# A change to a kernel

A Trainium2 kernel in raw Bass. Each change is traced through the code before it is run; then its result is given, and at the end why.

## The inputs

From the reference program:

~~~python
kernel_name = 'mk_adj_preln_d4_adj_r2_dc1f47'
~~~

The reference program's inputs, by name, type and shape:

~~~text
x: float32 [16, 512, 256]
adj: float32 [16, 512, 512]
L0_gnn_W1: float32 [512, 256]
L0_gnn_b1: float32 [512]
L0_gnn_gamma: float32 [512]
L0_gnn_beta: float32 [512]
L0_gnn_W2: float32 [256, 512]
L0_gnn_b2: float32 [256]
L1_gnn_Wv: float32 [256, 256]
L1_gnn_bv: float32 [256]
L1_gnn_aw: float32 [512, 1]
L1_gnn_ab: float32 [1]
L1_gnn_Wk: float32 [3, 256, 256]
L1_gnn_bk: float32 [3, 256]
L2_gnn_Wp: float32 [8, 256, 32]
L2_gnn_bp: float32 [8, 32]
L2_gnn_C: float32 [8, 32, 32]
L3_gnn_kernel: float32 [256, 256]
~~~

## The kernel

This version passes the check below. Parts that the changes do not touch are left out, as marked.

~~~python
from contextlib import ExitStack
import concourse.bass as bass
from concourse import mybir
F32 = mybir.dt.float32
F32R = mybir.dt.float32r
ALU = mybir.AluOpType
ACT = mybir.ActivationFunctionType
P = 128
EPS = 1e-5
SLOPE = 0.2
class Signal:
    def __init__(self, sem, per, step=1):
        self.sem, self.per, self.step = sem, per, step
    def after(self, g, k, ago=0):
        return g.turn * (self.per * self.step) + (k - (g.delay + ago) * self.per) * self.step
class Chain(Signal):
    def begin(self):
        self.n = 0
    def link(self, instruction):
        self.n += 1
        instruction.then_inc(self.sem, 1)
    def end(self):
        assert self.n == self.per, (self.n, self.per)
class Graph:
    def __init__(self, turn, delay):
        self.turn, self.delay = turn, delay
    def index(self):
        return self.turn - self.delay
    def exists(self, graphs):
        return not isinstance(self.turn, int) or 0 <= self.index() < graphs
def seen(g, ago):
    return not isinstance(g.turn, int) or g.index() >= ago
def run_turn(b, graphs, steps):
    for delay, step, *which in steps:
        g = Graph(b, delay)
        if g.exists(graphs):
            step(g, *which)
def graph_layers(nc, x, adj, adjT, W1T, b1, gamma, beta, W2T, b2, WvT, bv, aw, ab, Wk, bk, Wp, bp, CT, K3, out):
    G, N, D = x.shape
    NT, DT = N // P, D // P
    DH = W1T.shape[1]
    HT_ = DH // P
    HEADS = 2 * 4
    KH = D // HEADS
    UNITS = 2 * NT
    assert NT == 4 and DT == 2 and KH == 32 and DH == 512
    with ExitStack() as ctx:
        def sb(name, shape, dt=F32):
            return ctx.enter_context(nc.sbuf_tensor(name, shape, dt))
        def sem(name):
            return ctx.enter_context(nc.semaphore(name))
# ... lines 52 to 54 left out
        rows = sb("rows", [P, NT, N])
# ... lines 56 to 58 left out
        hf = sb("hf", [P, NT, D])
# ... lines 60 to 65 left out
        xp_n = sb("xp_n", [P, NT, D])
# ... lines 67 to 71 left out
        y_part = att[:, 1, 0:2].rearrange("p t (u d) -> p (t u) d", d=D)
        xh_t = sb("xh_t", [P, 2, N])
        exp_s = lambda i: hf[:, 2 * (i % 2):2 * (i % 2) + 2].rearrange("p t d -> p (t d)")
        w1 = sb("w1", [P, 2, DT, DH], F32R)
        w2 = sb("w2", [P, 2, HT_, D], F32R)
        wk = sb("wk", [P, 2, DT, 2 * D], F32R)
        wq = sb("wq", [P, 2, DT, D], F32R)
        v1 = sb("v1", [P, 2, DT, P], F32R)
        wp = sb("wp", [P, 2, DT, D], F32R)
        k3 = sb("k3", [P, 2, DT, D], F32R)
        ct = sb("ct", [P, DT, P])
        sel = sb("sel", [P, P], F32R)
        rowb = sb("rowb", [P, 2, D], F32R)
        b1_bc = sb("b1_bc", [P, DH])
        b2_bc = sb("b2_bc", [P, D])
        v2_bc = sb("v2_bc", [P, D])
        ident = sb("ident", [P, P])
        prm = sb("prm", [P, 24])
        gam_c, bet_c, bp_c = prm[:, 0:4], prm[:, 4:8], prm[:, 8:10]
        aw_c, bv_c, ab_c, bva = prm[:, 10:14], prm[:, 14:16], prm[:, 16:17], prm[:, 17:19]
        cst, asum = prm[:, 19:20], prm[:, 20:22]
        mhalf = sb("mhalf", [P, 4])
        cnt = sb("cnt", [P, NT])
        be = sb("be", [P, NT])
        dsum = sb("dsum", [P, NT])
        dmax = sb("dmax", [P, NT])
        dn = sb("dn", [P, NT])
        si = sb("si", [P, 2, NT])
        rs = sb("rs", [P, NT])
        bns_f = sb("bns_f", [P, NT, 6])
        mean_f = sb("mean_f", [P, 3, NT])
        tmp_f = sb("tmp_f", [P, 2, NT])
        var_f = sb("var_f", [P, 3, NT])
        rstd_f = sb("rstd_f", [P, 3, NT])
# ... lines 106 to 109 left out
        rstd_b = sb("rstd_b", [P, 2, NT])
        msum = sb("msum", [P, NT])
        mask = sb("mask", [P, NT])
        ring_f = [ctx.enter_context(nc.psum_tensor(f"ring_f{i}", [P, N], F32)) for i in range(3)]
        ring_b = [ctx.enter_context(nc.psum_tensor(f"ring_b{i}", [P, 2, N], F32)) for i in range(2)]
        pv_acc = ctx.enter_context(nc.psum_tensor("pv_acc", [P, N], F32))
        T_M, T_U, T_CONV, T_ZT, T_XW, T_M2, T_Y, T_HT, T_SJ, T_Q, T_TT, T_R, T_X2 = (
            0, 2, 4, 8, 12, 14, 16, 18, 20, 21, 25, 29, 31)
        FRONT_TILES = 33
        H_M, H_U, H_ZT, H_XW, H_M2, H_HT, H_Q, H_TT, H_R = 0, 2, 4, 8, 10, 12, 14, 18, 22
        B_HT, B_XP, B_XC, B_XN, B_S, B_OT, B_TT, B_O = 0, 1, 2, 3, 4, 20, 21, 22
        BACK_TILES = 23
        def back_bank(tile):
            return (tile + (tile >= B_OT)) % 2
        def drained_at(tile):
            return tile + 1 if tile < T_SJ else tile
        def back_drained_at(tile):
            return {B_HT: 1, B_XC: 2, B_OT: 19, B_TT: 20}.get(tile, tile - B_S + 3)
        STACK_LOADS = 3 * 4
        STACK = 3 * KH
# ... lines 130 to 136 left out
        stored = Signal(sem("stored"), 1, 16)
        inc_made = Signal(sem("inc_made"), 2)
        var_made = Signal(sem("var_made"), 3)
        normed = Signal(sem("normed"), 2)
        h_hi_made = Signal(sem("h_hi_made"), 1)
        z_made = Signal(sem("z_made"), NT)
        si_made = Signal(sem("si_made"), 2)
        max_made = Signal(sem("max_made"), NT)
        trans_made = Signal(sem("trans_made"), NT)
        drained = Signal(sem("drained"), FRONT_TILES - 1)
        var_b_made = Signal(sem("var_b_made"), 2)
        normed_b = Signal(sem("normed_b"), 2)
        x_kept = Signal(sem("x_kept"), 1)
        xp_hi_made = Signal(sem("xp_hi_made"), 1)
        mask_made = Signal(sem("mask_made"), 1)
        drained_b = Signal(sem("drained_b"), 20)
        dve_f = Chain(sem("dve_f"), 18)
        dve_b = Chain(sem("dve_b"), 6)
        h_made = Signal(sem("h_made"), 2)
        hi_made = Signal(sem("hi_made"), 24)
        relu_made = Signal(sem("relu_made"), NT)
        exp_made = Signal(sem("exp_made"), NT)
        h_b_made = Signal(sem("h_b_made"), 2)
# ... lines 160 to 169 left out
        full = Signal(sem("full"), FRONT_TILES)
# ... lines 171 to 173 left out
        const_made = sem("const_made")
        set_dve = sem("set_dve")
        set_pe = sem("set_pe")
        set_act = sem("set_act")
        PARAM_LOADS = 20
        SET_FIRST = 25
        SET_DONE = 42
        BE_LINK = 5
        stage, stage2 = att[:].rearrange("p a h n -> p (a h n)"), hb[:].rearrange("p t d -> p (t d)")
        staged = lambda a: a.rearrange("p (t n) -> p t n", t=2)
        weights = ((w1, staged(stage[:, 0:1024])), (wk[:, :, :, 0:D], staged(stage[:, 2048:2560])),
                   (wk[:, :, :, D:2 * D], staged(stage[:, 2560:3072])), (wq, staged(stage[:, 3072:3584])),
                   (wp, staged(stage[:, 3584:4096])), (k3, staged(stage2[:, 0:512])))
        block = ctx.enter_context(nc.Block())
        def all_turns(engine, turn):
            for b in (-1, 0, 1, 2):
                turn(b)
            with engine.Fori(3, G - 1) as b:
                turn(b)
            for b in (G - 1, G, G + 1):
                turn(b)
        @block.sync
        def _(sp):
            nat = lambda a: a.rearrange("(t p) n -> p t n", p=P)
            def load_x(g):
                sp.dma_start(x_in[:], nat(x[g.index()])).then_inc(x_loaded.sem, 16)
            def load_adj(g):
                sp.dma_start(adj_n[:], nat(adj[g.index()])).then_inc(adj_loaded.sem, 16)
            def load_wrow(g):
                sp.dma_start(wrow[:], adj[g.index()][0:1, :].broadcast_to([P, N])).then_inc(wrow_loaded.sem, 16)
            def load_adjt(g):
                sp.dma_start(rows[:], nat(adjT[g.index()])).then_inc(adjt_loaded.sem, 16)
            def load_at(g):
                sp.dma_start(at[:], nat(adjT[g.index()])).then_inc(at_loaded.sem, 16)
# ... lines 208 to 236 left out
            def stack(dst, src, part, group, loaded):
                for h in range(4):
                    sp.dma_start(
                        dst[32 * group:32 * group + 32, h:HEADS:4, :].bitcast(F32),
                        src[32 * h:32 * h + 32, part, :].rearrange("p (t n) -> p t n", t=2).bitcast(F32),
                    ).then_inc(loaded.sem, 16)
# ... lines 243 to 258 left out
            def next_x(g):
                if seen(g, 1):
                    sp.wait_ge(xh_sum.sem, xh_sum.after(g, 1, ago=1))
                    load_x(g)
            def next_wrow(g):
                if seen(g, 1):
                    sp.wait_ge(drained.sem, drained.after(g, drained_at(T_CONV), ago=1))
                    load_wrow(g)
            def next_adj(g):
                if seen(g, 1):
                    sp.wait_ge(trans_made.sem, trans_made.after(g, NT, ago=1))
                    load_adj(g)
            def next_adjt(g):
                if seen(g, 1):
                    sp.wait_ge(full.sem, full.after(g, T_TT + NT, ago=1))
                    load_adjt(g)
            def next_at(g):
                if seen(g, 1):
                    sp.wait_ge(full_b.sem, full_b.after(g, B_TT + 1, ago=1))
                    load_at(g)
            def store(g):
                sp.wait_ge(y_made.sem, y_made.after(g, 1))
                sp.dma_start(nat(out[g.index()]), xb[:]).then_inc(stored.sem, 16)
            def turn(b):
                run_turn(b, G, (
                    (-1, next_x), (-1, next_adjt), (-1, next_wrow), (-1, next_adj), (0, next_at), (1, store),
                    (0, stack_p), (0, stack_c),
                ))
# ... lines 287 to 295 left out
            def rstd(g, k):
                pool.wait_ge(var_made.sem, var_made.after(g, k + 1))
                pool.tensor_tensor(rstd_f[:, k], var_f[:, k], mhalf[:], ALU.pow).then_inc(rstd_made.sem, 1)
            def rstd_back(g, k):
                pool.wait_ge(var_b_made.sem, var_b_made.after(g, k + 1))
                pool.tensor_tensor(rstd_b[:, k], var_b[:, k], mhalf[:], ALU.pow).then_inc(rstd_b_made.sem, 1)
            def f_norm0(g):
                rstd(g, 0)
            def f_h0(g):
                pool.wait_ge(h_hi_made.sem, h_hi_made.after(g, 1))
                pool.tensor_tensor(m1[:, 1], hf[:], m1[:, 0].bitcast(F32), ALU.subtract)\
                    .then_inc(h_lo_made.sem, 1)
# ... lines 308 to 316 left out
            def f_rstd1(g):
                rstd(g, 1)
            def f_rstd2(g):
                rstd(g, 2)
            def k_rstd2(g):
                rstd_back(g, 0)
            def k_rstd3(g):
                rstd_back(g, 1)
            def k_xp(g):
                pool.wait_ge(xp_hi_made.sem, xp_hi_made.after(g, 1))
                pool.tensor_tensor(xp_s[:, 1], att[:, 0, 0:2].rearrange("p t n -> p (t n)"),
                                   xp_s[:, 0].bitcast(F32), ALU.subtract).then_inc(xp_lo_made.sem, 1)
            def k_y(g):
                pool.wait_ge(copied_b.sem, copied_b.after(g, 3))
                pool.tensor_tensor(xb[:], y_part, xb[:], ALU.add).then_inc(y_made.sem, 1)
            def turn(b):
                run_turn(b, G, (
                    (2, k_y), (1, k_xp), (0, f_sum), (0, f_rstd2), (-1, f_norm0), (-1, f_h0), (1, k_rstd3),
                    (0, k_rstd2), (-1, f_rstd1),
                ))
            all_turns(pool, turn)
        @block.scalar
        def _(act):
            def set_up():
                act.wait_ge(par_loaded, 16 * PARAM_LOADS)
                for w, src in weights:
                    act.activation(w[:, 0], src, ACT.Copy).then_inc(set_act, 1)
            def hi(g, tile, dst):
                act.wait_ge(full.sem, full.after(g, tile + 1))
                act.activation(dst, ring_f[tile % 3][:], ACT.Copy).then_inc(hi_made.sem, 1)
            def hi_scaled(g, k, tile, dst_of):
                act.wait_ge(full.sem, full.after(g, tile + 1))
                for i in range(2):
                    t = 2 * k + i
                    ins = act.activation(dst_of(t), ring_f[tile % 3][:, i * D:(i + 1) * D], ACT.Copy,
                                         scale=be[:, t:t + 1])
                ins.then_inc(hi_made.sem, 1)
            def relu_h(g, k):
                act.wait_ge(normed.sem, normed.after(g, k + 1))
                act.activation(hf[:], hf[:], ACT.Relu).then_inc(h_made.sem, 1)
            def f_m(g):
                act.wait_ge(dve_f.sem, dve_f.after(g, BE_LINK))
                for k in range(2):
                    hi_scaled(g, k, T_M + k, lambda t: m2[:, 0, t * D:(t + 1) * D])
            def f_u(g):
                for c in range(2):
                    hi(g, T_U + c, uz[:, 0, c * N:(c + 1) * N])
            def f_conv1(g):
                if not seen(g, 1):
                    set_up()
                for i in range(NT):
                    act.wait_ge(drained.sem, drained.after(g, drained_at(T_CONV + i)))
                    act.activation(rows[:, i], rows[:, i], ACT.Relu).then_inc(relu_made.sem, 1)
            def f_zT(g):
                for k in range(HT_):
                    hi(g, T_ZT + k, uz[:].rearrange("p a n -> p (a n)")[:, k * N:(k + 1) * N])
            def f_xw(g, k):
                hi(g, T_XW + k, m1[:, 0, 2 * k:2 * k + 2].rearrange("p t d -> p (t d)"))
            def f_m2(g):
                for k in range(2):
                    hi_scaled(g, k, T_M2 + k, lambda t: m2[:, 0, t * D:(t + 1) * D])
            def f_hT(g):
                for c in range(2):
                    hi(g, T_HT + c, uz[:, 0, c * N:(c + 1) * N])
            def f_exp(g, i):
                if i == 0:
                    act.wait_ge(si_made.sem, si_made.after(g, 2))
                    act.wait_ge(full.sem, full.after(g, T_SJ + 1))
                act.activation(rows[:, i], ring_f[T_SJ % 3][:], ACT.Exp, bias=si[:, 0, i:i + 1], scale=1.0)
                if i >= 2:
                    act.wait_ge(max_made.sem, max_made.after(g, i - 1))
                act.activation(exp_s(i), ring_f[T_SJ % 3][:], ACT.Exp, bias=si[:, 1, i:i + 1],
                               scale=SLOPE).then_inc(exp_made.sem, 1)
            def f_q(g, i):
                tile = T_Q + i
                act.wait_ge(full.sem, full.after(g, tile + 1))
                act.activation(m1[:, 0, i], ring_f[tile % 3][:, 0:D], ACT.Copy).then_inc(hi_made.sem, 1)
            def f_tt(g):
                for j in range(NT):
                    hi(g, T_TT + j, inc_n[:, j])
            def f_r(g, k):
                hi(g, T_R + k, m2[:, 0, k * 2 * D:(k + 1) * 2 * D])
            pair = lambda tile: ring_b[back_bank(tile)]
            def k_norm2(g):
                act.wait_ge(normed_b.sem, normed_b.after(g, 1))
                act.activation(hb[:], hb[:], ACT.Relu).then_inc(h_b_made.sem, 1)
            def k_hT(g):
                act.wait_ge(full_b.sem, full_b.after(g, B_HT + 1))
                act.activation(xc_s[:, 0], pair(B_HT)[:].rearrange("p t n -> p (t n)"), ACT.Copy)\
                   .then_inc(hi_b_made.sem, 1)
            def k_xp(g):
                act.wait_ge(full_b.sem, full_b.after(g, B_XP + 1))
                for c in range(2):
                    ins = act.activation(att[:, 0, c], pair(B_XP)[:, c], ACT.Identity, bias=bp_c[:, c:c + 1],
                                         scale=1.0)
                ins.then_inc(copied_b.sem, 1)
            def k_xc(g):
                act.wait_ge(full_b.sem, full_b.after(g, B_XC + 1))
                act.activation(xc_s[:, 0], pair(B_XC)[:].rearrange("p t n -> p (t n)"), ACT.Copy)\
                   .then_inc(hi_b_made.sem, 1)
                act.wait_ge(full_b.sem, full_b.after(g, B_XN + 1))
                act.activation(xp_n[:].rearrange("p t d -> p (t d)"), pair(B_XN)[:].rearrange("p t n -> p (t n)"),
                               ACT.Copy).then_inc(copied_b.sem, 1)
            def xh_copy(g, part):
                act.wait_ge(pv_made.sem, pv_made.after(g, 4 * part + 4))
                act.activation(xh_t[:, part], pv_acc[:], ACT.Copy).then_inc(xh_copied.sem, 1)
            def k_unit(g, u):
                for half in range(2):
                    act.wait_ge(drained_b.sem, drained_b.after(g, back_drained_at(B_S + 2 * u + half)))
                    v = att[:, u % 2, 2 * half:2 * half + 2]
                    act.activation(v, v, ACT.Tanh).then_inc(tanh_made.sem, 1)
                if u == 4:
                    xh_copy(g, 0)
            def k_outT(g):
                xh_copy(g, 1)
            def k_norm3(g):
                act.wait_ge(normed_b.sem, normed_b.after(g, 2))
                for i in range(NT):
                    ins = act.activation(hb[:, i], hb[:, i], ACT.Relu, accum_out=msum[:, i:i + 1])
                ins.then_inc(h_b_made.sem, 1)
            def k_ax(g):
                act.wait_ge(full_b.sem, full_b.after(g, B_TT + 1))
                act.activation(stk_c[:, 0:2], pair(B_TT)[:], ACT.Copy).then_inc(hi_b_made.sem, 1)
            def k_out(g):
                act.wait_ge(full_b.sem, full_b.after(g, B_O + 1))
                act.wait_ge(mask_made.sem, mask_made.after(g, 1))
                for i in range(NT):
                    ins = act.activation(y_part[:, i], pair(B_O)[:, i // 2, (i % 2) * D:(i % 2) * D + D], ACT.Relu,
                                         scale=mask[:, i:i + 1])
                ins.then_inc(copied_b.sem, 1)
            def f_h0(g):
                relu_h(g, 0)
            def f_norm1(g):
                relu_h(g, 1)
            def turn(b):
                run_turn(b, G, (
                    (0, f_m), (2, k_ax), (0, f_u), (1, k_norm2), (0, f_conv1), (1, k_hT), (2, k_out), (0, f_zT),
                    (1, k_xp), (0, f_xw, 0), (0, f_xw, 1), (1, k_xc), (0, f_m2), (0, f_norm1), (0, f_hT),
                    (1, k_unit, 0), (0, f_exp, 0), (0, f_q, 0), (1, k_unit, 1), (0, f_exp, 1), (1, k_unit, 2),
                    (0, f_exp, 2), (0, f_exp, 3), (1, k_unit, 3), (1, k_unit, 4), (0, f_q, 1), (0, f_q, 2),
                    (0, f_q, 3), (0, f_tt), (1, k_unit, 5), (1, k_unit, 6), (1, k_unit, 7), (0, f_r, 0), (0, f_r, 1),
                    (-1, f_h0), (1, k_outT), (1, k_norm3),
                ))
            all_turns(act, turn)
        @block.vector
        def _(dve):
            n_set = [0]
            def step(ins, now=False):
                n_set[0] += 1
                ins.then_inc(set_dve, 1)
                if now:
                    dve.wait_ge(set_dve, n_set[0])
            def split(dst_hi, dst_lo, src):
                step(dve.tensor_copy(dst_hi, src), now=True)
                step(dve.tensor_tensor(dst_lo, src, dst_hi.bitcast(F32), ALU.subtract))
            def weight_lo(k):
                w, src = weights[k]
                dve.wait_ge(set_act, k + 1)
                step(dve.tensor_tensor(w[:, 1], src, w[:, 0].bitcast(F32), ALU.subtract))
            def bias_row(k, src, tmp):
                step(dve.tensor_copy(rowb[0:1, k], src[0:1]), now=True)
                step(dve.tensor_copy(tmp[32:33], src[32:33]), now=True)
                step(dve.tensor_tensor(rowb[32:33, k], src[32:33], tmp[32:33].bitcast(F32), ALU.subtract))
            def set_up():
# ... lines 481 to 503 left out
                assert n_set[0] == SET_FIRST, n_set[0]
                dve.wait_ge(set_dve, SET_FIRST)
            def set_up_weights():
                for k in range(1, len(weights)):
                    weight_lo(k)
            def set_up_rest():
                step(dve.tensor_tensor(xh_t[0:64, 0, 0:D], xh_t[0:64, 0, 0:D], xh_t[0:64, 0, D:2 * D], ALU.add), now=True)
                step(dve.tensor_tensor(xh_t[0:64, 0, 0:D], xh_t[0:64, 0, 0:D], xh_t[0:64, 1, 0:D], ALU.add), now=True)
                bias_row(1, xh_t[0:64, 0, 0:D], xc_s[0:64, 0, 0:D])
                for c in range(DT):
                    split(v1[:, 0, c], v1[:, 1, c], ring_b[0][:, 1, c * P:(c + 1) * P])
                step(dve.tensor_copy(v2_bc[:], ring_b[1][:, 0, 0:D]))
                step(dve.tensor_scalar(cst, pv_acc[:, 0:1], ab_c, None, ALU.add), now=True)
                step(dve.tensor_tensor(cst, pv_acc[:, 1:2], cst, ALU.add))
                assert n_set[0] == SET_DONE, n_set[0]
                dve.wait_ge(set_dve, SET_DONE)
            def here(chain, g):
                dve.wait_ge(chain.sem, chain.after(g, chain.n))
            def stats(chain, g, src, width, bns, mean, var, tmp, ready, given=None):
                if given is None:
                    for i in range(NT):
# ... lines 525 to 537 left out
            def lo(g, k, tile, dst, hi_part):
                dve.wait_ge(hi_made.sem, hi_made.after(g, k + 1))
                dve.tensor_tensor(dst, ring_f[tile % 3][:], hi_part.bitcast(F32), ALU.subtract)\
                   .then_inc(drained.sem, 1)
            def lo_scaled(g, k, h, tile, dst_of, hi_of):
                dve.wait_ge(hi_made.sem, hi_made.after(g, h + 1))
                for i in range(2):
                    t = 2 * k + i
                    ins = dve.scalar_tensor_tensor(dst_of(t), ring_f[tile % 3][:, i * D:(i + 1) * D], be[:, t:t + 1],
                                                   hi_of(t).bitcast(F32), ALU.mult, ALU.subtract)
                ins.then_inc(drained.sem, 1)
            def f_H(g):
                dve.wait_ge(adj_loaded.sem, adj_loaded.after(g, 1))
                if seen(g, 1):
                    dve.wait_ge(full.sem, full.after(g, FRONT_TILES, ago=1))
                dve.tensor_scalar(inc_n[:], adj_n[:], 0.0, None, ALU.not_equal).then_inc(inc_made.sem, 1)
# ... lines 554 to 575 left out
            def f_stats0(g):
                dve_f.begin()
                dve.wait_ge(x_loaded.sem, x_loaded.after(g, 1))
                stats(dve_f, g, x_in, D, bns_f, mean_f[:, 0], var_f[:, 0], tmp_f, var_made)
            def f_norm0(g):
                dve.wait_ge(rstd_made.sem, rstd_made.after(g, 1))
                for i in range(NT):
                    ins = dve.tensor_scalar(hf[:, i], x_in[:, i], mean_f[:, 0, i:i + 1], rstd_f[:, 0, i:i + 1],
                                            ALU.subtract, ALU.mult)
                ins.then_inc(normed.sem, 1)
            def f_h0(g):
                dve.wait_ge(h_made.sem, h_made.after(g, 1))
                if seen(g, 1):
                    dve.wait_ge(full.sem, full.after(g, T_R + 2, ago=1))
                dve.tensor_copy(m1[:, 0], hf[:]).then_inc(h_hi_made.sem, 1)
            def f_m(g):
                for k in range(2):
                    lo_scaled(g, k, H_M + k, T_M + k, lambda t: m2[:, 1, t * D:(t + 1) * D],
                              lambda t: m2[:, 0, t * D:(t + 1) * D])
            def f_u(g):
                for c in range(2):
                    lo(g, H_U + c, T_U + c, uz[:, 1, c * N:(c + 1) * N], uz[:, 0, c * N:(c + 1) * N])
            def f_conv1(g):
                def node_stats(i):
                    dve.wait_ge(relu_made.sem, relu_made.after(g, i + 1))
                    return dve.bn_stats(bns_f[:, i], rows[:, i])
# ... lines 602 to 611 left out
            def f_z(g):
                dve.wait_ge(rstd_made.sem, rstd_made.after(g, 2))
                for i in range(NT):
                    dve.tensor_scalar(rows[:, i], rows[:, i], mean_f[:, 1, i:i + 1], rstd_f[:, 1, i:i + 1],
                                      ALU.subtract, ALU.mult).then_inc(z_made.sem, 1)
            def f_zT(g):
                for k in range(HT_):
                    lo(g, H_ZT + k, T_ZT + k, m2[:].rearrange("p a n -> p (a n)")[:, k * N:(k + 1) * N],
                       uz[:].rearrange("p a n -> p (a n)")[:, k * N:(k + 1) * N])
                if not seen(g, 1):
                    set_up_weights()
            def f_xw(g, k):
                v = m1[:, :, 2 * k:2 * k + 2].rearrange("p a t d -> p a (t d)")
                lo(g, H_XW + k, T_XW + k, v[:, 1], v[:, 0])
                if k == 1 and not seen(g, 1):
                    set_up_rest()
            def f_m2(g):
                for k in range(2):
                    lo_scaled(g, k, H_M2 + k, T_M2 + k, lambda t: m2[:, 1, t * D:(t + 1) * D],
                              lambda t: m2[:, 0, t * D:(t + 1) * D])
            def f_y(g):
                dve.wait_ge(xh_sum.sem, xh_sum.after(g, 2))
                for k in range(2):
                    tile = T_Y + k
                    dve.wait_ge(full.sem, full.after(g, tile + 1))
                    for i in range(2):
                        t = 2 * k + i
                        ins = dve.scalar_tensor_tensor(xf[:, t], ring_f[tile % 3][:, i * D:(i + 1) * D],
                                                       dn[:, t:t + 1], xf[:, t], ALU.mult, ALU.add)
                    ins.then_inc(drained.sem, 1)
            def f_stats2(g):
                dve.wait_ge(drained.sem, drained.after(g, drained_at(T_Y + 1)))
                stats(dve_f, g, xf, D, bns_f, mean_f[:, 2], var_f[:, 2], tmp_f, var_made)
            def f_norm1(g):
                dve.wait_ge(rstd_made.sem, rstd_made.after(g, 3))
                for i in range(NT):
                    ins = dve.tensor_scalar(hf[:, i], xf[:, i], mean_f[:, 2, i:i + 1], rstd_f[:, 2, i:i + 1],
                                            ALU.subtract, ALU.mult)
                ins.then_inc(normed.sem, 1)
            def f_hT(g):
                for c in range(2):
                    lo(g, H_HT + c, T_HT + c, uz[:, 1, c * N:(c + 1) * N], uz[:, 0, c * N:(c + 1) * N])
            def f_si(g):
                dve.wait_ge(h_made.sem, h_made.after(g, 2))
                for i in range(NT):
                    ins = dve.scalar_tensor_tensor(rows[:, i, 0:D], hf[:, i], 1.0, v2_bc[:], ALU.mult, ALU.mult,
                                                   accum_out=si[:, 0, i:i + 1])
                dve_f.link(ins)
                here(dve_f, g)
                dve.tensor_scalar(si[:, 0], si[:, 0], cst, None, ALU.add).then_inc(si_made.sem, 1)
                dve.wait_ge(si_made.sem, si_made.after(g, 1))
                dve.tensor_scalar(si[:, 1], si[:, 0], SLOPE, None, ALU.mult).then_inc(si_made.sem, 1)
            def f_q(g, i):
                tile = T_Q + i
                dve.wait_ge(hi_made.sem, hi_made.after(g, H_Q + i + 1))
                dve.tensor_tensor(m1[:, 1, i], ring_f[tile % 3][:, 0:D], m1[:, 0, i].bitcast(F32), ALU.subtract)\
                   .then_inc(drained.sem, 1)
            def masked(g, i):
                dve.wait_ge(max_made.sem, max_made.after(g, i + 1))
                return dve.scalar_tensor_tensor(rows[:, i], adj_n[:, i], 1.0, rows[:, i], ALU.mult, ALU.mult,
                                                accum_out=rs[:, i:i + 1])
            def f_alpha(g, i):
                dve.wait_ge(exp_made.sem, exp_made.after(g, i + 1))
                dve.tensor_tensor(rows[:, i], rows[:, i], exp_s(i), ALU.max).then_inc(max_made.sem, 1)
                if i:
                    masked(g, i - 1)
            def f_sums(g):
                dve_f.link(masked(g, NT - 1))
                here(dve_f, g)
                dve_f.link(dve.tensor_scalar(rs[:], rs[:], 1e-12, None, ALU.add))
                here(dve_f, g)
                dve_f.link(dve.reciprocal(rs[:], rs[:]))
            def f_trans(g):
                here(dve_f, g)
                for i in range(NT):
                    dve.tensor_scalar(rows[:, i], rows[:, i], rs[:, i:i + 1], None, ALU.mult)\
                       .then_inc(trans_made.sem, 1)
                dve_f.end()
            def f_tt(g):
                for j in range(NT):
                    lo(g, H_TT + j, T_TT + j, inc_t[:, j], inc_n[:, j])
            def f_r(g, k):
                v = slice(k * 2 * D, (k + 1) * 2 * D)
                lo(g, H_R + k, T_R + k, m2[:, 1, v], m2[:, 0, v])
            def f_x2(g, k):
                tile = T_X2 + k
                dve.wait_ge(full.sem, full.after(g, tile + 1))
                v = slice(2 * k, 2 * k + 2)
                dve.scalar_tensor_tensor(xf[:, v], ring_f[tile % 3][:].rearrange("p (t d) -> p t d", t=2), 0.0,
                                         xf[:, v], ALU.max, ALU.add).then_inc(drained.sem, 1)
            pair = lambda tile: ring_b[back_bank(tile)]
            def k_stats2(g):
                dve_b.begin()
                dve.wait_ge(drained.sem, drained.after(g, drained_at(T_X2 + 1)))
                stats(dve_b, g, xf, D, bns_b, mean_b[:, 0], var_b[:, 0], tmp_b, var_b_made)
            def norm_back(g, k, src):
                dve.wait_ge(rstd_b_made.sem, rstd_b_made.after(g, k + 1))
                for i in range(NT):
                    ins = dve.tensor_scalar(hb[:, i], src[:, i], mean_b[:, k, i:i + 1], rstd_b[:, k, i:i + 1],
                                            ALU.subtract, ALU.mult)
                ins.then_inc(normed_b.sem, 1)
            def k_norm2(g):
                norm_back(g, 0, xf)
            def k_keep(g):
                if seen(g, 1):
                    dve.wait_ge(stored.sem, stored.after(g, 1, ago=1))
                dve.tensor_copy(xb[:], xf[:]).then_inc(x_kept.sem, 1)
            def k_hT(g):
                dve.wait_ge(hi_b_made.sem, hi_b_made.after(g, 1))
                dve.tensor_tensor(xc_s[:, 1], pair(B_HT)[:].rearrange("p t n -> p (t n)"), xc_s[:, 0].bitcast(F32),
                                  ALU.subtract).then_inc(drained_b.sem, 1)
            def k_xp(g):
                if seen(g, 1):
                    dve.wait_ge(stk_p_loaded.sem, stk_p_loaded.after(g, STACK_LOADS, ago=1))
                dve.wait_ge(copied_b.sem, copied_b.after(g, 1))
                dve.tensor_copy(xp_s[:, 0], att[:, 0, 0:2].rearrange("p t n -> p (t n)")).then_inc(xp_hi_made.sem, 1)
            def k_xc(g):
                dve.wait_ge(hi_b_made.sem, hi_b_made.after(g, 2))
                dve.tensor_tensor(xc_s[:, 1], pair(B_XC)[:].rearrange("p t n -> p (t n)"), xc_s[:, 0].bitcast(F32),
                                  ALU.subtract).then_inc(drained_b.sem, 1)
# ... lines 732 to 755 left out
            def k_stats3(g):
                dve.wait_ge(drained_b.sem, drained_b.after(g, back_drained_at(B_OT)))
                stats(dve_b, g, xb, D, bns_b, mean_b[:, 1], var_b[:, 1], tmp_b, var_b_made)
                dve_b.end()
            def k_norm3(g):
                norm_back(g, 1, xb)
            def k_mask(g):
                dve.wait_ge(h_b_made.sem, h_b_made.after(g, 2))
                dve.tensor_scalar(mask[:], msum[:], 0.0, None, ALU.is_gt).then_inc(mask_made.sem, 1)
            def k_ax(g):
                dve.wait_ge(hi_b_made.sem, hi_b_made.after(g, 3))
                dve.tensor_tensor(stk_c[:, 2:4], pair(B_TT)[:], stk_c[:, 0:2].bitcast(F32), ALU.subtract)\
                   .then_inc(drained_b.sem, 1)
            def turn(b):
                run_turn(b, G, (
                    (1, f_x2, 0), (1, f_x2, 1), (2, k_mask), (0, f_H), (0, f_HT), (1, k_stats2), (0, f_m), (0, f_dn),
                    (0, f_u), (2, k_ax), (1, k_norm2), (0, f_conv1), (1, k_hT), (0, f_z), (0, f_zT), (1, k_xp),
                    (0, f_xw, 0), (1, k_keep), (0, f_xw, 1), (0, f_m2), (1, k_xc), (0, f_y), (0, f_stats2),
                    (0, f_norm1), (1, k_unit, 0), (0, f_si), (0, f_hT), (1, k_unit, 1), (0, f_alpha, 0), (0, f_q, 0),
                    (1, k_unit, 2), (0, f_alpha, 1), (1, k_unit, 3), (0, f_alpha, 2), (1, k_unit, 4),
                    (0, f_alpha, 3), (0, f_sums), (0, f_q, 1), (0, f_trans), (0, f_q, 2), (0, f_q, 3), (0, f_tt),
                    (1, k_unit, 5), (-1, f_stats0), (1, k_unit, 6), (1, k_unit, 7), (-1, f_norm0), (0, f_r, 0),
                    (-1, f_h0), (0, f_r, 1), (1, k_outT), (1, k_stats3), (1, k_norm3),
                ))
            all_turns(dve, turn)
        @block.tensor
        def _(pe):
            def products(dst, pairs, first=True, last=True):
                for n, (lhsT, rhs) in enumerate(pairs):
                    ins = pe.matmul(dst, lhsT, rhs, start=(first and n == 0), stop=(last and n == len(pairs) - 1),
                                    skip_group_check=True)
                return ins
            def three(lh, ll, rh, rl):
                return [(lh, rh), (lh, rl), (ll, rh)]
            def set_up():
                ones = xp_n[:, 0, 0:P]
                wvt = stage2[:, 512:1024].rearrange("p (t n) -> p t n", t=2)
                pe.wait_ge(par_loaded, 16 * PARAM_LOADS)
                pe.wait_ge(set_dve, 11)
                products(ring_b[0][0:64, 0, 0:D], [(xp_n[:, 1, k * 64:k * 64 + 64], stage[:, 1024 + k * D:1024 + (k + 1) * D])
                                                for k in range(HT_)])
                for c in range(DT):
                    products(ring_b[0][:, 1, c * P:(c + 1) * P], [(wvt[:, f, c * P:(c + 1) * P], xp_n[:, 2, f * P:(f + 1) * P])
                                                               for f in range(DT)])
                products(ring_b[1][:, 0, 0:D], [(xp_n[:, 3, f * P:(f + 1) * P], wvt[:, f]) for f in range(DT)])
                products(pv_acc[:, 0:2], [(ones, bva)]).then_inc(set_pe, 1)
                pe.wait_ge(set_dve, SET_FIRST)
            pe.wait_ge(const_made, 3)
            def bank(g, tile):
                before, ago = (tile - 3, 0) if tile >= 3 else (FRONT_TILES - 3 + tile, 1)
                if before == T_SJ:
                    if seen(g, ago):
                        pe.wait_ge(exp_made.sem, exp_made.after(g, NT, ago=ago))
                else:
                    if seen(g, ago):
                        pe.wait_ge(drained.sem, drained.after(g, drained_at(before), ago=ago))
                return ring_f[tile % 3]
            def bank_b(g, tile):
# ... lines 814 to 843 left out
            def conv(g, i, c):
                v = slice(c * N + i * P, c * N + (i + 1) * P)
                ps = bank(g, T_CONV + i) if c == 0 else ring_f[(T_CONV + i) % 3]
                ins = products(ps[:], three(uz[:, 0, v], uz[:, 1, v], w1[:, 0, c], w1[:, 1, c]), c == 0, c == 1)
                if c == 1:
                    ins.then_inc(full.sem, 1)
# ... lines 850 to 861 left out
            def f_zT(g):
                pe.wait_ge(z_made.sem, z_made.after(g, NT))
                for k in range(HT_):
                    ps = bank(g, T_ZT + k)
                    for i in range(NT):
                        ins = pe.transpose(ps[:, i * P:(i + 1) * P], rows[:, i, k * P:(k + 1) * P], ident[:])
                    ins.then_inc(full.sem, 1)
# ... lines 869 to 889 left out
            def f_m2(g):
                for half in range(2):
                    pe.wait_ge(drained.sem, drained.after(g, drained_at(T_XW + half)))
                    for k in range(2):
# ... lines 894 to 899 left out
                        if half == 1:
                            ins.then_inc(full.sem, 1)
            def f_y(g):
                for half in range(2):
                    pe.wait_ge(drained.sem, drained.after(g, drained_at(T_M2 + half)))
                    for k in range(2):
                        ps = bank(g, T_Y + k) if half == 0 else ring_f[(T_Y + k) % 3]
# ... lines 907 to 911 left out
                        if half == 1:
                            ins.then_inc(full.sem, 1)
            def f_hT(g):
                pe.wait_ge(h_made.sem, h_made.after(g, 2))
                for c in range(2):
                    ps = bank(g, T_HT + c)
                    for i in range(NT):
                        ins = pe.transpose(ps[:, i * P:(i + 1) * P], hf[:, i, c * P:(c + 1) * P], ident[:])
                    ins.then_inc(full.sem, 1)
            def h1t(i):
                return [(uz[:, 0, c * N + i * P:c * N + (i + 1) * P], uz[:, 1, c * N + i * P:c * N + (i + 1) * P])
                        for c in range(DT)]
            def f_sj(g):
                if not seen(g, 1):
                    pe.wait_ge(set_dve, SET_DONE)
                ps = bank(g, T_SJ)
                for c in range(DT):
                    pe.wait_ge(drained.sem, drained.after(g, drained_at(T_HT + c)))
                    v = slice(c * N, (c + 1) * N)
                    ins = products(ps[:], three(v1[:, 0, c], v1[:, 1, c], uz[:, 0, v], uz[:, 1, v]), c == 0, c == 1)
                ins.then_inc(full.sem, 1)
            def f_q(g, i):
                ps = bank(g, T_Q + i)
                pairs = []
                for c, (hh, hl) in enumerate(h1t(i)):
                    pairs += three(hh, hl, wq[:, 0, c], wq[:, 1, c])
                products(ps[:, 0:D], pairs).then_inc(full.sem, 1)
            def f_tt(g):
                pe.wait_ge(trans_made.sem, trans_made.after(g, NT))
                for j in range(NT):
                    ps = bank(g, T_TT + j)
                    for i in range(NT):
                        ins = pe.transpose(ps[:, i * P:(i + 1) * P], rows[:, i, j * P:(j + 1) * P], ident[:])
                    ins.then_inc(full.sem, 1)
            def hop(g, tile, prev, w_at, bias, part, split_at):
                for q in range(2):
                    if part == 0:
# ... lines 949 to 954 left out
                if part == 0:
                    pe.wait_ge(drained.sem, drained.after(g, drained_at(split_at)))
                else:
                    pe.wait_ge(drained.sem, drained.after(g, drained_at(tile - 1)))
                for q in range(2):
                    for i in (2 * q, 2 * q + 1):
# ... lines 961 to 968 left out
            def f_r(g, part):
                hop(g, T_R, lambda half, j: m1[:, half, j], D, False, part, T_TT + 1)
            def f_x2(g, part):
                hop(g, T_X2, lambda half, j: m2[:, half, j * D:(j + 1) * D], 0, True, part, T_R)
# ... lines 973 to 1048 left out
                        pairs += three(stk_c[:, c, v], stk_c[:, 2 + c, v], k3[:, 0, c], k3[:, 1, c])
                    ins = products(ps[:, i // 2, (i % 2) * D:(i % 2 + 1) * D], pairs)
                ins.then_inc(full_b.sem, 1)
            def turn(b):
                run_turn(b, G, (
                    (0, f_u), (0, f_conv1), (1, k_hT), (2, k_out), (1, k_xp), (0, f_zT), (0, f_xw, 0), (0, f_xw, 1),
                    (1, k_xc), (0, f_m2), (0, f_y), (1, k_scores, 0), (0, f_hT), (1, k_scores, 1), (0, f_sj),
                    (0, f_q, 0), (1, k_attend, 0), (1, k_scores, 2), (1, k_attend, 1), (1, k_scores, 3),
                    (1, k_attend, 2), (1, k_scores, 4), (0, f_q, 1), (0, f_q, 2), (1, k_attend, 3), (0, f_q, 3),
                    (1, k_scores, 5), (1, k_attend, 4), (0, f_tt), (0, f_r, 0), (1, k_scores, 6), (1, k_attend, 5),
                    (1, k_scores, 7), (0, f_r, 1), (1, k_attend, 6), (1, k_attend, 7), (1, k_outT), (0, f_x2, 0),
                    (0, f_x2, 1), (1, k_ax, 0), (-1, f_m), (1, k_ax, 1),
                ))
            all_turns(pe, turn)
def kernel(**inputs):
# ... lines 1064 to 1068 left out
    C = a["L2_gnn_C"]
# ... lines 1070 to 1086 left out
    for name, v in data.items():
        arrays[f"in_{name}"] = flat(v)
        args.append(nc.dram_tensor(f"in_{name}", v.shape, mybir.dt.from_np(v.dtype), kind="ExternalInput").ap())
    out = nc.dram_tensor("out_x", a["x"].shape, F32, kind="ExternalOutput").ap()
# ... lines 1091 to 1094 left out
~~~

## The check

Each version is built for the chip and then run in the instruction-level simulator with its race detector on. The run must end, and the outputs must be finite and agree with the reference within bounds. A version can fail by a data race, a semaphore race, a deadlock, NaN or inf, wrong values, a read of memory that it has not written, or a refusal by the build. The simulator fills memory that was never written with NaN and refuses most reads of bytes that still belong to an earlier tile.

## Change 1, to the kernel above

~~~diff
--- before.py
+++ after.py
@@ -75,7 +75,7 @@
         w1 = sb("w1", [P, 2, DT, DH], F32R)
         w2 = sb("w2", [P, 2, HT_, D], F32R)
         wk = sb("wk", [P, 2, DT, 2 * D], F32R)
-        wq = sb("wq", [P, 2, DT, D], F32R)
+        wq = sb("wq", [P, 2, DT, D + 2], F32R)
         v1 = sb("v1", [P, 2, DT, P], F32R)
         wp = sb("wp", [P, 2, DT, D], F32R)
         k3 = sb("k3", [P, 2, DT, D], F32R)
@@ -84,8 +84,9 @@
         rowb = sb("rowb", [P, 2, D], F32R)
         b1_bc = sb("b1_bc", [P, DH])
         b2_bc = sb("b2_bc", [P, D])
-        v2_bc = sb("v2_bc", [P, D])
+        v2_c = sb("v2_c", [P, DT, 2])
         ident = sb("ident", [P, P])
+        cst2 = sb("cst2", [P, 2])
         prm = sb("prm", [P, 24])
         gam_c, bet_c, bp_c = prm[:, 0:4], prm[:, 4:8], prm[:, 8:10]
         aw_c, bv_c, ab_c, bva = prm[:, 10:14], prm[:, 14:16], prm[:, 16:17], prm[:, 17:19]
@@ -96,7 +97,7 @@
         dsum = sb("dsum", [P, NT])
         dmax = sb("dmax", [P, NT])
         dn = sb("dn", [P, NT])
-        si = sb("si", [P, 2, NT])
+        si = sb("si", [P, NT, 2])
         rs = sb("rs", [P, NT])
         bns_f = sb("bns_f", [P, NT, 6])
         mean_f = sb("mean_f", [P, 3, NT])
@@ -113,8 +114,8 @@
         ring_f = [ctx.enter_context(nc.psum_tensor(f"ring_f{i}", [P, N], F32)) for i in range(3)]
         ring_b = [ctx.enter_context(nc.psum_tensor(f"ring_b{i}", [P, 2, N], F32)) for i in range(2)]
         pv_acc = ctx.enter_context(nc.psum_tensor("pv_acc", [P, N], F32))
-        T_M, T_U, T_CONV, T_ZT, T_XW, T_M2, T_Y, T_HT, T_SJ, T_Q, T_TT, T_R, T_X2 = (
-            0, 2, 4, 8, 12, 14, 16, 18, 20, 21, 25, 29, 31)
+        T_M, T_U, T_CONV, T_ZT, T_XW, T_M2, T_Y, T_HT, T_Q, T_SJ, T_TT, T_R, T_X2 = (
+            0, 2, 4, 8, 12, 14, 16, 18, 20, 24, 25, 29, 31)
         FRONT_TILES = 33
         H_M, H_U, H_ZT, H_XW, H_M2, H_HT, H_Q, H_TT, H_R = 0, 2, 4, 8, 10, 12, 14, 18, 22
         B_HT, B_XP, B_XC, B_XN, B_S, B_OT, B_TT, B_O = 0, 1, 2, 3, 4, 20, 21, 22
@@ -140,7 +141,7 @@
         normed = Signal(sem("normed"), 2)
         h_hi_made = Signal(sem("h_hi_made"), 1)
         z_made = Signal(sem("z_made"), NT)
-        si_made = Signal(sem("si_made"), 2)
+        si_made = Signal(sem("si_made"), NT)
         max_made = Signal(sem("max_made"), NT)
         trans_made = Signal(sem("trans_made"), NT)
         drained = Signal(sem("drained"), FRONT_TILES - 1)
@@ -150,7 +151,7 @@
         xp_hi_made = Signal(sem("xp_hi_made"), 1)
         mask_made = Signal(sem("mask_made"), 1)
         drained_b = Signal(sem("drained_b"), 20)
-        dve_f = Chain(sem("dve_f"), 18)
+        dve_f = Chain(sem("dve_f"), 17)
         dve_b = Chain(sem("dve_b"), 6)
         h_made = Signal(sem("h_made"), 2)
         hi_made = Signal(sem("hi_made"), 24)
@@ -177,12 +178,12 @@
         set_act = sem("set_act")
         PARAM_LOADS = 20
         SET_FIRST = 25
-        SET_DONE = 42
+        SET_DONE = 48
         BE_LINK = 5
         stage, stage2 = att[:].rearrange("p a h n -> p (a h n)"), hb[:].rearrange("p t d -> p (t d)")
         staged = lambda a: a.rearrange("p (t n) -> p t n", t=2)
         weights = ((w1, staged(stage[:, 0:1024])), (wk[:, :, :, 0:D], staged(stage[:, 2048:2560])),
-                   (wk[:, :, :, D:2 * D], staged(stage[:, 2560:3072])), (wq, staged(stage[:, 3072:3584])),
+                   (wk[:, :, :, D:2 * D], staged(stage[:, 2560:3072])), (wq[:, :, :, 0:D], staged(stage[:, 3072:3584])),
                    (wp, staged(stage[:, 3584:4096])), (k3, staged(stage2[:, 0:512])))
         block = ctx.enter_context(nc.Block())
         def all_turns(engine, turn):
@@ -380,12 +381,12 @@
                     hi(g, T_HT + c, uz[:, 0, c * N:(c + 1) * N])
             def f_exp(g, i):
                 if i == 0:
-                    act.wait_ge(si_made.sem, si_made.after(g, 2))
+                    act.wait_ge(si_made.sem, si_made.after(g, NT))
                     act.wait_ge(full.sem, full.after(g, T_SJ + 1))
-                act.activation(rows[:, i], ring_f[T_SJ % 3][:], ACT.Exp, bias=si[:, 0, i:i + 1], scale=1.0)
+                act.activation(rows[:, i], ring_f[T_SJ % 3][:], ACT.Exp, bias=si[:, i, 0:1], scale=1.0)
                 if i >= 2:
                     act.wait_ge(max_made.sem, max_made.after(g, i - 1))
-                act.activation(exp_s(i), ring_f[T_SJ % 3][:], ACT.Exp, bias=si[:, 1, i:i + 1],
+                act.activation(exp_s(i), ring_f[T_SJ % 3][:], ACT.Exp, bias=si[:, i, 1:2],
                                scale=SLOPE).then_inc(exp_made.sem, 1)
             def f_q(g, i):
                 tile = T_Q + i
@@ -452,9 +453,9 @@
                 run_turn(b, G, (
                     (0, f_m), (2, k_ax), (0, f_u), (1, k_norm2), (0, f_conv1), (1, k_hT), (2, k_out), (0, f_zT),
                     (1, k_xp), (0, f_xw, 0), (0, f_xw, 1), (1, k_xc), (0, f_m2), (0, f_norm1), (0, f_hT),
-                    (1, k_unit, 0), (0, f_exp, 0), (0, f_q, 0), (1, k_unit, 1), (0, f_exp, 1), (1, k_unit, 2),
-                    (0, f_exp, 2), (0, f_exp, 3), (1, k_unit, 3), (1, k_unit, 4), (0, f_q, 1), (0, f_q, 2),
-                    (0, f_q, 3), (0, f_tt), (1, k_unit, 5), (1, k_unit, 6), (1, k_unit, 7), (0, f_r, 0), (0, f_r, 1),
+                    (1, k_unit, 0), (0, f_q, 0), (0, f_q, 1), (1, k_unit, 1), (0, f_q, 2), (0, f_q, 3), (0, f_exp, 0),
+                    (1, k_unit, 2), (0, f_exp, 1), (0, f_exp, 2), (1, k_unit, 3), (0, f_exp, 3), (1, k_unit, 4),
+                    (0, f_tt), (1, k_unit, 5), (1, k_unit, 6), (1, k_unit, 7), (0, f_r, 0), (0, f_r, 1),
                     (-1, f_h0), (1, k_outT), (1, k_norm3),
                 ))
             all_turns(act, turn)
@@ -512,9 +513,14 @@
                 bias_row(1, xh_t[0:64, 0, 0:D], xc_s[0:64, 0, 0:D])
                 for c in range(DT):
                     split(v1[:, 0, c], v1[:, 1, c], ring_b[0][:, 1, c * P:(c + 1) * P])
-                step(dve.tensor_copy(v2_bc[:], ring_b[1][:, 0, 0:D]))
+                for c in range(DT):
+                    step(dve.tensor_copy(v2_c[:, c, 0:1], ring_b[1][:, 0, 2 * c:2 * c + 1]))
+                    step(dve.tensor_scalar(v2_c[:, c, 1:2], ring_b[1][:, 0, 2 * c:2 * c + 1], SLOPE, None, ALU.mult),
+                         now=True)
+                split(wq[:, 0, :, D:D + 2], wq[:, 1, :, D:D + 2], v2_c[:])
                 step(dve.tensor_scalar(cst, pv_acc[:, 0:1], ab_c, None, ALU.add), now=True)
-                step(dve.tensor_tensor(cst, pv_acc[:, 1:2], cst, ALU.add))
+                step(dve.tensor_tensor(cst2[:, 0:1], pv_acc[:, 1:2], cst, ALU.add), now=True)
+                step(dve.tensor_scalar(cst2[:, 1:2], cst2[:, 0:1], SLOPE, None, ALU.mult))
                 assert n_set[0] == SET_DONE, n_set[0]
                 dve.wait_ge(set_dve, SET_DONE)
             def here(chain, g):
@@ -651,18 +657,10 @@
             def f_hT(g):
                 for c in range(2):
                     lo(g, H_HT + c, T_HT + c, uz[:, 1, c * N:(c + 1) * N], uz[:, 0, c * N:(c + 1) * N])
-            def f_si(g):
-                dve.wait_ge(h_made.sem, h_made.after(g, 2))
-                for i in range(NT):
-                    ins = dve.scalar_tensor_tensor(rows[:, i, 0:D], hf[:, i], 1.0, v2_bc[:], ALU.mult, ALU.mult,
-                                                   accum_out=si[:, 0, i:i + 1])
-                dve_f.link(ins)
-                here(dve_f, g)
-                dve.tensor_scalar(si[:, 0], si[:, 0], cst, None, ALU.add).then_inc(si_made.sem, 1)
-                dve.wait_ge(si_made.sem, si_made.after(g, 1))
-                dve.tensor_scalar(si[:, 1], si[:, 0], SLOPE, None, ALU.mult).then_inc(si_made.sem, 1)
             def f_q(g, i):
                 tile = T_Q + i
+                dve.wait_ge(full.sem, full.after(g, tile + 1))
+                dve.tensor_tensor(si[:, i], ring_f[tile % 3][:, D:D + 2], cst2[:], ALU.add).then_inc(si_made.sem, 1)
                 dve.wait_ge(hi_made.sem, hi_made.after(g, H_Q + i + 1))
                 dve.tensor_tensor(m1[:, 1, i], ring_f[tile % 3][:, 0:D], m1[:, 0, i].bitcast(F32), ALU.subtract)\
                    .then_inc(drained.sem, 1)
@@ -771,9 +769,9 @@
                     (1, f_x2, 0), (1, f_x2, 1), (2, k_mask), (0, f_H), (0, f_HT), (1, k_stats2), (0, f_m), (0, f_dn),
                     (0, f_u), (2, k_ax), (1, k_norm2), (0, f_conv1), (1, k_hT), (0, f_z), (0, f_zT), (1, k_xp),
                     (0, f_xw, 0), (1, k_keep), (0, f_xw, 1), (0, f_m2), (1, k_xc), (0, f_y), (0, f_stats2),
-                    (0, f_norm1), (1, k_unit, 0), (0, f_si), (0, f_hT), (1, k_unit, 1), (0, f_alpha, 0), (0, f_q, 0),
-                    (1, k_unit, 2), (0, f_alpha, 1), (1, k_unit, 3), (0, f_alpha, 2), (1, k_unit, 4),
-                    (0, f_alpha, 3), (0, f_sums), (0, f_q, 1), (0, f_trans), (0, f_q, 2), (0, f_q, 3), (0, f_tt),
+                    (0, f_norm1), (1, k_unit, 0), (0, f_hT), (1, k_unit, 1), (0, f_q, 0), (0, f_q, 1),
+                    (1, k_unit, 2), (0, f_q, 2), (0, f_q, 3), (0, f_alpha, 0), (1, k_unit, 3), (0, f_alpha, 1),
+                    (0, f_alpha, 2), (1, k_unit, 4), (0, f_alpha, 3), (0, f_sums), (0, f_trans), (0, f_tt),
                     (1, k_unit, 5), (-1, f_stats0), (1, k_unit, 6), (1, k_unit, 7), (-1, f_norm0), (0, f_r, 0),
                     (-1, f_h0), (0, f_r, 1), (1, k_outT), (1, k_stats3), (1, k_norm3),
                 ))
@@ -797,7 +795,9 @@
                 for c in range(DT):
                     products(ring_b[0][:, 1, c * P:(c + 1) * P], [(wvt[:, f, c * P:(c + 1) * P], xp_n[:, 2, f * P:(f + 1) * P])
                                                                for f in range(DT)])
-                products(ring_b[1][:, 0, 0:D], [(xp_n[:, 3, f * P:(f + 1) * P], wvt[:, f]) for f in range(DT)])
+                for c in range(DT):
+                    products(ring_b[1][:, 0, 2 * c:2 * c + 2], [(wvt[:, f, c * P:(c + 1) * P], xp_n[:, 3, f * P:f * P + 2])
+                                                                for f in range(DT)])
                 products(pv_acc[:, 0:2], [(ones, bva)]).then_inc(set_pe, 1)
                 pe.wait_ge(set_dve, SET_FIRST)
             pe.wait_ge(const_made, 3)
@@ -922,20 +922,21 @@
                 return [(uz[:, 0, c * N + i * P:c * N + (i + 1) * P], uz[:, 1, c * N + i * P:c * N + (i + 1) * P])
                         for c in range(DT)]
             def f_sj(g):
-                if not seen(g, 1):
-                    pe.wait_ge(set_dve, SET_DONE)
                 ps = bank(g, T_SJ)
                 for c in range(DT):
-                    pe.wait_ge(drained.sem, drained.after(g, drained_at(T_HT + c)))
                     v = slice(c * N, (c + 1) * N)
                     ins = products(ps[:], three(v1[:, 0, c], v1[:, 1, c], uz[:, 0, v], uz[:, 1, v]), c == 0, c == 1)
                 ins.then_inc(full.sem, 1)
             def f_q(g, i):
+                if i == 0 and not seen(g, 1):
+                    pe.wait_ge(set_dve, SET_DONE)
                 ps = bank(g, T_Q + i)
+                if i == 0:
+                    pe.wait_ge(drained.sem, drained.after(g, drained_at(T_HT + 1)))
                 pairs = []
                 for c, (hh, hl) in enumerate(h1t(i)):
                     pairs += three(hh, hl, wq[:, 0, c], wq[:, 1, c])
-                products(ps[:, 0:D], pairs).then_inc(full.sem, 1)
+                products(ps[:, 0:D + 2], pairs).then_inc(full.sem, 1)
             def f_tt(g):
                 pe.wait_ge(trans_made.sem, trans_made.after(g, NT))
                 for j in range(NT):
@@ -1052,9 +1053,9 @@
             def turn(b):
                 run_turn(b, G, (
                     (0, f_u), (0, f_conv1), (1, k_hT), (2, k_out), (1, k_xp), (0, f_zT), (0, f_xw, 0), (0, f_xw, 1),
-                    (1, k_xc), (0, f_m2), (0, f_y), (1, k_scores, 0), (0, f_hT), (1, k_scores, 1), (0, f_sj),
-                    (0, f_q, 0), (1, k_attend, 0), (1, k_scores, 2), (1, k_attend, 1), (1, k_scores, 3),
-                    (1, k_attend, 2), (1, k_scores, 4), (0, f_q, 1), (0, f_q, 2), (1, k_attend, 3), (0, f_q, 3),
+                    (1, k_xc), (0, f_m2), (0, f_y), (1, k_scores, 0), (0, f_hT), (1, k_scores, 1), (0, f_q, 0),
+                    (0, f_q, 1), (1, k_attend, 0), (1, k_scores, 2), (0, f_q, 2), (0, f_q, 3), (0, f_sj),
+                    (1, k_attend, 1), (1, k_scores, 3), (1, k_attend, 2), (1, k_scores, 4), (1, k_attend, 3),
                     (1, k_scores, 5), (1, k_attend, 4), (0, f_tt), (0, f_r, 0), (1, k_scores, 6), (1, k_attend, 5),
                     (1, k_scores, 7), (0, f_r, 1), (1, k_attend, 6), (1, k_attend, 7), (1, k_outT), (0, f_x2, 0),
                     (0, f_x2, 1), (1, k_ax, 0), (-1, f_m), (1, k_ax, 1),
~~~

### Trace

1. The hunks in order.
- `wq` grows to `D + 2` = 258 columns. `v2_bc` goes; `v2_c` [P,2,2] and `cst2` [P,2] come. `si` becomes [P,NT,2].
- `T_Q` = 20..23 and `T_SJ` = 24 swap places.
- `si_made` per graph 2 to 4; `dve_f` 18 to 17; `SET_DONE` 42 to 48. The `weights` entry of `wq` is cut to `0:D`.
- ScalarE `f_exp` takes biases `si[:, i, 0:1]` and `si[:, i, 1:2]` after `si_made` 4; its turn order changes.
- VectorE `set_up_rest` fills `v2_c`, two `wq` columns and `cst2`. `f_si` is removed; `f_q` gains an add out of PSUM; its turn order changes.
- TensorE `set_up` makes v2 as columns in `ring_b[1]`. `f_sj` loses its waits, `f_q` gains them and writes 258 columns; its turn order changes.

2. Set-up count. The old tail was one `v2_bc` copy and two `cst` steps: 3. The new one is 4 steps for `v2_c`, 2 for `split`, 3 for `cst`/`cst2`: 9. 42 + 6 = 48, so the assert holds. The chain loses only the link of `f_si`: 18 - 1 = 17, and `BE_LINK` 5 is reached earlier in the turn.

3. New operands in set-up. The old product used `xp_n[:, 3, f*P:...]` as the stationary operand and gave every partition the same row, so its columns must be equal. The new product has `wvt[:, f, c*P:...]` stationary and two of those columns moving, giving v2[c*128+p] twice. For c=0 it fills columns 0:2, for c=1 columns 2:4. The second start clears bits, not data, per the Trainium skill's PSUM page, and group 0 is already complete. VectorE reads columns 0 and 2, both written.

4. Who writes `wq[..., D:D+2]` before PE reads it? `split` writes both halves from `v2_c`, whose writers are covered by `now=True` on each second step. `weight_lo(3)` and ScalarE write `0:D`. PE reads after `pe.wait_ge(set_dve, SET_DONE)` in `f_q` 0. `cst2[:, 0:1]` is followed by a wait before column 1 reads it, and the final wait for 48 covers later use. Arithmetic: column D gives h·v2, column D+1 gives SLOPE·h·v2, and `cst2` matches. Correct.

5. Tile numbering. `drained_at` gives 21..24 for tiles 20..23 and 25 for tile 25; the total remains 32. PE issues HT, q0..q3, sj, tt, so `full` reaches 21,22,23,24,25 for these tiles. ScalarE's `hi_made` order is HT, q0..q3, tt, matching 12, 14..17, 18. Consistent.

6. Ring banks. Tiles 18,19 use banks 0,1; q0..q3 use 2,0,1,2; sj uses 0; tt uses 1,2,0,1. Is each predecessor waited for? q0 waits for tile 17, q1 for 18, q2 for 19, q3 for 20, sj for 21, tt0 for 22, tt1 for 23; tt2 has `before == T_SJ` and waits `exp_made` 4. Closed by `bank`.

7. Waits lost with `f_sj` and `f_si`. `f_q` 0 waits `drained_at(T_HT + 1)` = 20, covering both chunks of `uz`, and `f_sj` follows on the same blocking stream. The `h_made` wait protected a VectorE read of `hf` that is gone. `f_exp` overwrites `hf` only after `full` for `T_SJ`, past the `f_hT` transposes. The next VectorE writes of `hf` follow `f_alpha`, which waits `exp_made`. `si[:, i]` of the next graph is written after that too.

8. Is there a wait cycle in the new orders? Every q comes before sj on PE, and VectorE and ScalarE both run q0..q3 before alpha0/exp0. exp2 needs max_made 1 (alpha0), which waits only for exp0. exp3 needs alpha1, behind VectorE `k_unit` 3, whose scores PE issues after sj and `attend` 1. `attend` 1 needs ScalarE unit 1, issued before q2. No cycle appears on the printed lines; the waits in `k_unit`, `k_scores` and `k_attend` are partly left out.

9. The new add in VectorE `f_q`:
`dve.wait_ge(full.sem, full.after(g, tile + 1))`
`dve.tensor_tensor(si[:, i], ring_f[tile % 3][:, D:D + 2], cst2[:], ALU.add)`.
One input is PSUM, one SBUF, both fp32 at aligned addresses; legal. What else touches that bank then? ScalarE `f_q` waits for the same `full` value and runs
`act.activation(m1[:, 0, i], ring_f[tile % 3][:, 0:D], ACT.Copy)`.
For g=0, i=0: both wait for `full` >= 21 and both read `ring_f[2]`, one 2 KiB bank, all 128 partitions. ScalarE reads columns 0..255, VectorE 256..257.

10. Does anything order these two reads? VectorE waits `hi_made` only after the add, for the subtract. ScalarE has no wait on `si_made` before its copy; `si_made` is waited for only in `f_exp` 0, after all four copies. So neither read is ordered before the other. In the earlier version the first VectorE access to a q bank came after `hi_made`, hence after ScalarE's copy. The other hi/lo pairs printed here (`lo`, `lo_scaled`, `k_hT`, `k_xc`, `k_ax`) keep that order.

11. Do disjoint columns or two reads excuse it? The Trainium skill's PSUM page says that any two of TensorE, ScalarE and VectorE on one bank and quadrant at once collide, reads against reads included, disjoint columns included, and that colliding readers mostly get wrong data. The same holds for i=1 (bank 0), i=2 (bank 1) and i=3 (bank 2), in every graph. When both engines are idle at `full` they start together; a late engine could miss the overlap, but nothing forces that.

12. Space: `wq` adds 32 bytes per partition, `v2_c` and `cst2` 24, while `v2_bc` frees 1024; the total falls.

13. Forecast: counts, banks, producers and values close. The remaining fault is the unordered pair of reads of one PSUM bank by ScalarE and VectorE in `f_q`, met first at tile 20 of graph 0. A detector that reports PSUM bank conflicts should stop there; the doubt is whether it counts two reads.

Verdict before the run: it fails with a data race (chance of passing: 27 in 100).

### Result

The version failed with a data race.

~~~text
PsumBankConflict: PSUM bank conflict (core 0): Activation READ(ring_f2) and the earlier DVE READ(ring_f2) both use PSUM bank 2, partitions 0-31, and nothing orders them: the earlier instruction is DVE instruction #135 and engine Activation is only synchronized with DVE instructions through #134.
Prior Instruction I-1514 : DVE TensorTensor wait:S[full]>=21 out=[dt.float32@si_set:[[8, 128], [1, 2]]] in=[dt.float32@ring_f2_set+256:[[512, 128], [1, 2]], dt.float32@cst2_set:[[2, 128], [1, 2]]] op=AluOpType.add  update:S[si_made]++1
Current Instruction I-519 : ACT Activation wait:S[full]>=21 out=[dt.float32r@m1_set:[[2048, 128], [1, 256]]] in=[dt.float32@ring_f2_set:[[512, 128], [1, 256]], 0, 1, 0] func=ActivationFunctionType.Copy  update:S[hi_made]++1
~~~

## Trying a fix

Steps 9 and 10 found this fault. I-1514 is the VectorE add on `ring_f2` columns 256 and 257, I-519 the ScalarE copy of columns 0 to 255; both wait only for `full` >= 21. The add belongs behind `hi_made`, like the subtract, for all four tiles.

~~~diff
--- before.py
+++ after.py
@@ -660,7 +660,6 @@
             def f_q(g, i):
                 tile = T_Q + i
-                dve.wait_ge(full.sem, full.after(g, tile + 1))
+                dve.wait_ge(hi_made.sem, hi_made.after(g, H_Q + i + 1))
                 dve.tensor_tensor(si[:, i], ring_f[tile % 3][:, D:D + 2], cst2[:], ALU.add).then_inc(si_made.sem, 1)
-                dve.wait_ge(hi_made.sem, hi_made.after(g, H_Q + i + 1))
                 dve.tensor_tensor(m1[:, 1, i], ring_f[tile % 3][:, 0:D], m1[:, 0, i].bitcast(F32), ALU.subtract)\
                    .then_inc(drained.sem, 1)
~~~

The copy now completes before either VectorE read of the bank, and `hi_made` carries the order after TensorE's `full` as in `lo`. The subtract that raises `drained` still comes last. No count or space total changes. No cycle arises: all four ScalarE copies precede the `si_made` wait in `f_exp` 0. The remaining risk is a hidden fault in the new set-up columns, in left-out lines of the unit steps, or in the reordered turns. Chance of passing: 85 in 100.

The patched version passed the check.

The run confirms that with the add behind `hi_made` the two reads of each q bank are ordered; the patched version was not run on a chip. The patch cures the fault. It gives up only the overlap of the `si` add with ScalarE's copy, which was the conflict itself, and keeps the rest of the change. The forecast's left-out unit steps and new set-up columns brought no fault to light in the check.

## Why change 1 failed

The deciding rule is in the Trainium skill's PSUM page: ScalarE and VectorE must not access one bank and quadrant at once, two reads and disjoint columns included. In the original kernel VectorE first touched a q bank after `hi_made`, when ScalarE's copy was complete. That page measured such reads returning wrong data with status 1004, with fewer wrong elements for smaller reads, so on a chip values read while the two overlap could be wrong; this kernel was not run there.

The trace in hindsight. The forecast before the run was right, by the right cause. Steps 9 to 11 decided it.

The result settles the doubt of step 13: the detector does count two reads of one bank, at disjoint columns. The patched version, which changes only the waits in VectorE's `f_q`, also bears out the set-up count of 48, the chain of 17, the tile numbering and the issue orders in the simulator.

Step 8 rested partly on the left-out bodies of `k_unit`, `k_scores` and `k_attend`. Step 3's equal columns of `xp_n` rested on inference, since the set-up lines that fill them are left out.

To carry over. When a change adds an access to a PSUM bank by a second engine, check for a wait that orders it against the other engine's accesses to the same bank and quadrant, reads and writes alike. A shared wait on the producer does not order the two readers, and disjoint columns do not excuse them.
